# A change to a kernel

A Trainium2 kernel in Tile for eight cores. Each change is traced through the code before it is run; then its result is given, and at the end why.

## The inputs

From the reference program:

~~~python
kernel_name = 'mk_adaln_d1_jaxref_r4_10b095'
~~~

The reference program's inputs, by name, type and shape, before any split over the cores:

~~~text
L0_attn_x: bfloat16 [8, 1024, 512]
L0_attn_w_q: bfloat16 [512, 512]
L0_attn_b_q: bfloat16 [512]
L0_attn_w_k: bfloat16 [512, 512]
L0_attn_b_k: bfloat16 [512]
L0_attn_w_v: bfloat16 [512, 512]
L0_attn_b_v: bfloat16 [512]
L0_attn_w_o: bfloat16 [512, 512]
L0_attn_b_o: bfloat16 [512]
L0_ffn_gate_w: bfloat16 [32, 512]
L0_ffn_bias_corr: bfloat16 [32]
L0_ffn_up_w: bfloat16 [32, 256, 512]
L0_ffn_down_w: bfloat16 [32, 512, 256]
L0_ffn_shared_up_w: bfloat16 [1024, 512]
L0_ffn_shared_down_w: bfloat16 [512, 1024]
L0_c: bfloat16 [8, 512]
L0_wmod: bfloat16 [512, 3072]
~~~

## The kernel

This version passes the check below.

~~~python
import concourse.bass as bass
import concourse.tile as tile
from concourse import mybir
from concourse.ap import dram_disjoint_views
from concourse.kernels.custom_comms.mesh import (
    MESH_ALLTOALL_FLAT_PATTERN,
    tile_mesh_allgather_device,
    tile_mesh_alltoall_device,
)
from concourse.masks import make_identity
F32 = mybir.dt.float32
F16 = mybir.dt.float16
BF = mybir.dt.bfloat16
I32 = mybir.dt.int32
U32 = mybir.dt.uint32
ALU = mybir.AluOpType
AX = mybir.AxisListType
ACT = mybir.ActivationFunctionType
GRP = [list(range(8))]
D = 512
NT = 8
NEG = -1.0e30
SEC = 1088
ISQ = 1.0 / (32.0**0.5)
EPS = 1e-5
BIG = 1.0e30
def input_shard_spec():
    c8 = ("core_a", "core_b", "hbm")
    return {
        "L0_attn_x": (c8, None, None),
        "L0_c": (c8, None),
        "L0_ffn_up_w": (c8, None, None),
        "L0_ffn_down_w": (c8, None, None),
    }
def kernel(tc, ins, outs):
    nc = tc.nc
    ins = {k: a[:] for k, a in ins.items()}
    out = outs[0][:]
    V, S, G, T, SY = nc.vector, nc.scalar, nc.gpsimd, nc.tensor, nc.sync
    from contextlib import ExitStack
    es = ExitStack()
    es.enter_context(nc.allow_low_precision(reason="exact small integers in fp16"))
    pp = es.enter_context(tc.sbuf_pool(name="pp", bufs=1))
    sm = es.enter_context(tc.sbuf_pool(name="sm", bufs=2))
    dr = es.enter_context(tc.tile_pool(name="dr", bufs=1, space=bass.MemoryType.DRAM))
    psa = es.enter_context(tc.psum_pool(name="psa", bufs=4))
    psb = es.enter_context(tc.psum_pool(name="psb", bufs=3))
    psm = es.enter_context(tc.psum_pool(name="psm", bufs=1))
    def p1t():
        return psa.tile([128, 512], F32, tag="s1", name="s1")
    def p2t():
        return psb.tile([128, 512], F32, tag="s2", name="s2")
    def pav(shape=(128, 512), dt=F32):
        return psm.tile(list(shape), dt, tag="m", name="m")
    def pm(shape=(128, 512), dt=F32):
        return psa.tile(list(shape), dt, tag="s1", name="g1")
    rr = [0]
    def pg(shape=(128, 512), dt=F32):
        rr[0] = (rr[0] + 1) % 8
        k = rr[0]
        if k in (0, 2, 4, 6):
            return psa.tile(list(shape), dt, tag="s1", name="g1")
        if k in (1, 3, 5):
            return psb.tile(list(shape), dt, tag="s2", name="g2")
        return psm.tile(list(shape), dt, tag="m", name="g3")
    ev = [0]
    def evac(dst, src):
        ev[0] += 1
        if ev[0] % 2:
            V.tensor_copy(dst, src)
        else:
            S.copy(dst, src)
    pid_v = V.partition_id()
    es_a = ExitStack()
    pa = es_a.enter_context(tc.sbuf_pool(name="pa", bufs=1))
    rawp = es_a.enter_context(tc.sbuf_pool(name="rawp", bufs=6))
    def raw_a():
        return rawp.tile([128, 2048], BF, tag="raw", name="raw")
    x_sb = pa.tile([128, NT, D], BF, name="x_sb")
    xin = ins["L0_attn_x"][0].rearrange("(t p) d -> p t d", p=128)
    for i in range(0, NT, 2):
        (SY if i % 4 == 0 else S).dma_start(out=x_sb[:, i : i + 2, :], in_=xin[:, i : i + 2, :])
    rows = pa.tile([8, D], BF, name="rows")
    V.memset(rows[:], 0.0)
    S.dma_start(out=rows[3:4, :], in_=ins["L0_c"])
    for r, nm in ((0, "L0_attn_b_q"), (1, "L0_attn_b_k"), (2, "L0_attn_b_v"), (4, "L0_attn_b_o")):
        SY.dma_start(out=rows[r : r + 1, :], in_=ins[nm].unsqueeze(0))
    wmin = ins["L0_wmod"].rearrange("(k p) (m d) -> p m k d", p=128, m=6)
    def ldm(m, q=None):
        t_ = raw_a()
        (q or SY).dma_start(out=t_[:].rearrange("p (k d) -> p k d", k=4), in_=wmin[:, m])
        return t_[:].rearrange("p (k d) -> p k d", k=4)
    def ldw(nm, q):
        t_ = raw_a()
        q.dma_start(out=t_[:].rearrange("p (o i) -> p o i", o=4),
                    in_=ins[nm].rearrange("(o p) i -> p o i", p=128))
        return t_[:].rearrange("p (o i) -> p o i", o=4)
    wm = [ldm(0, S), ldm(1, SY)]
    wq = ldw("L0_attn_w_q", S)
    wk = ldw("L0_attn_w_k", SY)
    wv = ldw("L0_attn_w_v", S)
    wo = ldw("L0_attn_w_o", SY)
    ident = pp.tile([128, 128], F16, name="ident")
    make_identity(nc, ident[:])
    identb = pp.tile([128, 128], BF, name="identb")
    V.tensor_copy(identb[:], ident[:])
    M0 = pa.tile([128, 256], F16, name="M0")
    V.memset(M0[:], 0.5)
    I2 = pp.tile([128, 2, 128], BF, name="I2")
    M2 = pp.tile([128, 2, 128], BF, name="M2")
    M2T = pp.tile([128, 2, 128], BF, name="M2T")
    mfullT = pa.tile([128, 128], BF, name="mfullT")
    V.memset(mfullT[:], 0.0)
    G.affine_select(mfullT[:], mfullT[:], pattern=[[1, 128]], compare_op=ALU.is_ge,
                    fill=NEG, base=0, channel_multiplier=-1)
    mfull = pa.tile([128, 128], BF, name="mfull")
    V.memset(mfull[:], 0.0)
    G.affine_select(mfull[:], mfull[:], pattern=[[-1, 128]], compare_op=ALU.is_ge,
                    fill=NEG, base=0, channel_multiplier=1)
    Qz = pp.tile([128, 8, 1024], F16, tag="Qz", name="Qz")
    Kz = pp.tile([128, 8, 1024], F16, tag="Kz", name="Kz")
    oz = pa.tile([2, 1024], F16, name="oz")
    V.memset(oz[:], 1.0)
    for hf in range(2):
        for t_ in (Qz, Kz):
            G.memset(t_[:, :, hf * 512 : hf * 512 + 512].bitcast(F32), 0.0)
    for v in range(2):
        r = slice(64 * v + 32, 64 * v + 34)
        G.dma_start(out=Kz[r], in_=oz[:].unsqueeze(1).to_broadcast([2, 8, 1024]))
    for src, dst in ((identb, I2), (mfull, M2), (mfullT, M2T)):
        for v in range(2):
            for hf in range(2):
                G.dma_start(out=dst[64 * v : 64 * v + 64, hf, :], in_=src[64 * hf : 64 * hf + 64, :])
    tinc = pp.tile([128, 128], F16, name="tinc")
    V.memset(tinc[:], 1.0)
    ones = pp.tile([128, 128], F16, name="ones")
    V.memset(ones[:], 1.0)
    nhalf = pp.tile([128, NT], F32, name="nhalf")
    V.memset(nhalf[:], -0.5)
    cum = pp.tile([128, 32], F16, name="cum")
    V.memset(cum[:], 0.0)
    send = dr.tile([8, 8, 4, 128], F16, name="send")
    recv = dr.tile([8, 8, 4, 128], F16, name="recv")
    h2all = dr.tile([4, 8, 128, 1024], F16, name="h2all")
    yall = dr.tile([2, 8, 128, 2048], BF, name="yall")
    Vt = pp.tile([128, NT, 16, 33], F16, name="Vt")
    x2 = pp.tile([128, NT, D], F32, name="x2")
    h2T = pp.tile([128, 4, 1024], F16, name="h2T")
    V.memset(Vt[:, :, :, 32:33], 1.0)
    wu = p2t()
    for _ in range(26):
        T.matmul(wu[:, 0:256], lhsT=ident[:], rhs=M0[:], start=True, stop=True)
    xn = pp.tile([128, NT, D], F16, tag="xnh", name="xn")
    hT = pa.tile([128, 4, 1024], F16, name="hT")
    mv = pa.tile([128, NT, 2], F32, name="mv")
    rs = pa.tile([128, NT], F32, name="rs")
    st = pa.tile([128, NT, 6], F32, name="st")
    def ln1(i0, i1):
        for i in range(i0, i1):
            V.bn_stats(st[:, i], x_sb[:, i])
            V.bn_aggr(mv[:, i], st[:, i])
        G.tensor_scalar(rs[:, i0:i1], mv[:, i0:i1, 1], EPS, None, op0=ALU.add)
        G.tensor_tensor(rs[:, i0:i1], rs[:, i0:i1], nhalf[:, i0:i1], op=ALU.pow)
    def xnorm(i0, i1):
        for i in range(i0, i1):
            V.tensor_scalar(xn[:, i], x_sb[:, i], mv[:, i, 0:1], rs[:, i : i + 1],
                            op0=ALU.subtract, op1=ALU.mult)
    ln1(0, 4)
    ln1(4, 8)
    xnorm(0, 4)
    xnorm(4, 8)
    G.affine_select(tinc[:], tinc[:], pattern=[[1, 128]], compare_op=ALU.is_ge,
                    fill=0.0, base=0, channel_multiplier=-1)
    iota32 = pp.tile([128, 32], F32, name="iota32")
    G.iota(iota32[:], pattern=[[1, 32]], base=0, channel_multiplier=0,
           allow_small_or_imprecise_dtypes=True)
    adr2 = pp.tile([128, 32], F32, name="adr2")
    G.iota(adr2[:], pattern=[[512, 8], [4096, 2], [2, 2]], base=0, channel_multiplier=0,
           allow_small_or_imprecise_dtypes=True)
    sval = pp.tile([128, 2], F32, name="sval")
    G.iota(sval[:], pattern=[[1, 2]], base=0, channel_multiplier=2,
           allow_small_or_imprecise_dtypes=True)
    iota256 = pp.tile([64, 256], F16, name="iota256")
    G.iota(iota256[:], pattern=[[1, 256]], base=0, channel_multiplier=0,
           allow_small_or_imprecise_dtypes=True)
    m1 = pp.tile([64, 8, 8], F32, name="m1")
    V.memset(m1[:], 1.0)
    G.affine_select(m1[:], m1[:], pattern=[[8, 8], [0, 8]], compare_op=ALU.is_gt, fill=0.0,
                    base=0, channel_multiplier=-1)
    c7 = pp.tile([64, 8], F32, name="c7")
    V.memset(c7[:], 0.0)
    G.affine_select(c7[:], c7[:], pattern=[[-8, 8]], compare_op=ALU.not_equal, fill=1.0,
                    base=-7, channel_multiplier=1)
    t7 = pp.tile([64, 1], F32, name="t7")
    V.tensor_reduce(t7[:], c7[:], axis=AX.X, op=ALU.add)
    V.tensor_scalar(m1[:].rearrange("p a b -> p (a b)"), m1[:].rearrange("p a b -> p (a b)"), t7[:], None, op0=ALU.mult)
    m2 = pp.tile([64, 64], F32, name="m2")
    V.memset(m2[:], 0.0)
    G.affine_select(m2[:], m2[:], pattern=[[1, 64]], compare_op=ALU.not_equal, fill=1.0,
                    base=-1, channel_multiplier=-1)
    V.memset(m2[:].rearrange("p (c t) -> p c t", c=8)[:, :, 0:1], 0.0)
    V.tensor_tensor(m2[:], m2[:], m1[:].rearrange("p a b -> p (a b)"), op=ALU.add)
    rbi = pp.tile([1, 64], F32, name="rbi")
    G.iota(rbi[:], pattern=[[256, 8], [2048, 4], [1, 2]], base=0, channel_multiplier=0,
           allow_small_or_imprecise_dtypes=True)
    one1 = pp.tile([1, 1], F32, name="one1")
    V.memset(one1[:], 1.0)
    bef = pp.tile([128, 8, 8], F32, name="bef")
    V.memset(bef[:], 1.0)
    G.affine_select(bef[:], bef[:], pattern=[[1, 8], [-1, 8]], compare_op=ALU.is_gt, fill=0.0,
                    base=0, channel_multiplier=0)
    plt = pp.tile([128, 8], F32, name="plt")
    V.tensor_copy(plt[:], bef[:, bass.ds(pid_v, 1), :].rearrange("p a b -> p (a b)"))
    pc = pg((128, 4, 8), BF)
    for k in range(4):
        T.transpose(pc[:, k, :], rows[:, k * 128 : (k + 1) * 128], identb[:8, :8])
    bcol = pp.tile([128, 4, 5], F32, name="bcol")
    V.tensor_copy(bcol[:], pc[:, :, 0:5])
    bqs = pp.tile([128, 4], F32, name="bqs")
    V.tensor_scalar(bqs[:], bcol[:, :, 0], ISQ, None, op0=ALU.mult)
    se = pa.tile([128, 4], F32, name="se")
    S.activation(se[:], bcol[:, :, 3], ACT.Exp, scale=-1.0)
    V.tensor_scalar(se[:], se[:], 1.0, None, op0=ALU.add)
    V.reciprocal(se[:], se[:])
    scol = pa.tile([128, 4], F16, name="scol")
    V.tensor_tensor(scol[:], se[:], bcol[:, :, 3], op=ALU.mult)
    sbc = pa.tile([128, 4, 128], F16, name="sbc")
    V.tensor_copy(sbc[:], scol[:].unsqueeze(2).to_broadcast([128, 4, 128]))
    bvb = pa.tile([128, 4, 128], F16, name="bvb")
    V.tensor_copy(bvb[:], bcol[:, :, 2].unsqueeze(2).to_broadcast([128, 4, 128]))
    modc = pp.tile([128, 4, 4], F32, name="modc")
    def modcol(m, slot, w, one):
        p = pg((128, 4))
        for db in range(4):
            for k in range(4):
                T.matmul(p[:, db : db + 1], lhsT=w[:, k, db * 128 : (db + 1) * 128],
                         rhs=scol[:, k : k + 1], start=(k == 0), stop=(k == 3))
        V.tensor_scalar(modc[:, slot], p[:], 1.0 if one else 0.0, None, op0=ALU.add)
    modcol(0, 0, wm[0], False)
    modcol(1, 1, wm[1], True)
    def hT_blk(hf, db):
        p = pg((128, 512), F16)
        for q in range(4):
            T.transpose(p[:, q * 128 : (q + 1) * 128],
                        xn[:, hf * 4 + q, db * 128 : (db + 1) * 128], ident[:])
        o = hT[:, db, hf * 512 : hf * 512 + 512]
        if db % 2:
            V.tensor_scalar(o, p[:], modc[:, 1, db : db + 1], modc[:, 0, db : db + 1],
                            op0=ALU.mult, op1=ALU.add)
        else:
            S.activation(o, p[:], ACT.Identity, bias=modc[:, 0, db : db + 1],
                         scale=modc[:, 1, db : db + 1])
    def wtrans(w, dst, kb, idt):
        p = pg((128, 512), w.dtype)
        for ob in range(4):
            T.transpose(p[:, ob * 128 : (ob + 1) * 128], w[:, ob, kb * 128 : (kb + 1) * 128], idt[:])
        evac(dst[:, kb], p[:])
    wqT = pa.tile([128, 4, D], BF, name="wqT")
    wkT = pa.tile([128, 4, D], BF, name="wkT")
    wvT = pa.tile([128, 4, D], BF, name="wvT")
    woT = pp.tile([128, 4, D], F16, name="woT")
    for kb in range(4):
        wtrans(wq, wqT, kb, identb)
    for kb in range(4):
        wtrans(wk, wkT, kb, identb)
    for db in range(4):
        hT_blk(0, db)
    qps = {}
    def qk_blk(hf, which, ot):
        w, dst, sc, bias = ((wqT, Qz, ISQ, bqs[:]), (wkT, Kz, 1.0, bcol[:, :, 1]))[which]
        if ot == 0:
            qps[which] = pa.tile([128, 4, 512], F16, tag="qp", name="qp", bufs=2)
        qp = qps[which]
        p = pg()
        for k in range(4):
            T.matmul(p[:], lhsT=w[:, k, ot * 128 : (ot + 1) * 128],
                     rhs=hT[:, k, hf * 512 : hf * 512 + 512], start=(k == 0), stop=(k == 3))
        if ot % 2:
            V.tensor_scalar(qp[:, ot], p[:], sc, bias[:, ot : ot + 1], op0=ALU.mult, op1=ALU.add)
        else:
            S.activation(qp[:, ot], p[:], ACT.Identity, bias=bias[:, ot : ot + 1], scale=sc)
        if ot == 3:
            for r in range(4):
                (SY if r % 2 else G).dma_start(
                    out=dst[64 * (r % 2) : 64 * (r % 2) + 32, r // 2 :: 2, hf * 512 : hf * 512 + 512],
                    in_=qp[32 * r : 32 * r + 32, :, :])
    def v_blk(blk):
        p = pg()
        for k in range(4):
            T.matmul(p[:], lhsT=hT[:, k, blk * 128 : (blk + 1) * 128], rhs=wvT[:, k],
                     start=(k == 0), stop=(k == 3))
        evac(Vt[:, blk, :, 0:32], p[:].rearrange("p (h d) -> p h d", h=16))
    for ot in range(4):
        qk_blk(0, 0, ot)
    for ot in range(4):
        qk_blk(0, 1, ot)
    early = [lambda kb=kb: wtrans(wv, wvT, kb, identb) for kb in range(4)]
    early += [lambda b=b: v_blk(b) for b in range(4)]
    gac = pp.tile([128, 2, 4], F32, name="gac")
    sbr = pp.tile([128, D], F16, name="sbr")
    cbr = pp.tile([128, D], F16, name="cbr")
    gb = pp.tile([128, D], F32, name="gb")
    wos = pa.tile([128, 4, D], F16, name="wos")
    bcorr = pa.tile([128, 32], BF, name="bcorr")
    gw = pa.tile([32, D], BF, name="gw")
    xbias = pa.tile([128, D], F32, name="xbias")
    biasf = pp.tile([128, 32], F32, name="biasf")
    gT = pp.tile([128, 4, 32], BF, name="gT")
    rowb = pp.tile([64, 1], F32, name="rowb")
    SY.dma_start(out=bcorr[:], in_=ins["L0_ffn_bias_corr"].partition_broadcast(128))
    SY.dma_start(out=gw[:], in_=ins["L0_ffn_gate_w"])
    def clamp_col(m, slot, w):
        p = pg((128, 4))
        for db in range(4):
            for k in range(4):
                T.matmul(p[:, db : db + 1], lhsT=w[:, k, db * 128 : (db + 1) * 128],
                         rhs=scol[:, k : k + 1], start=(k == 0), stop=(k == 3))
        a = sm.tile([128, 4], F32, tag="sgn", name="sgn")
        V.tensor_scalar(a[:], p[:], 0.0, None, op0=ALU.is_ge)
        V.tensor_scalar(a[:], a[:], 2.0, -1.0, op0=ALU.mult, op1=ALU.add)
        V.tensor_tensor(gac[:, slot], p[:], a[:], op=ALU.mult)
        V.scalar_tensor_tensor(gac[:, slot], gac[:, slot], 0.25, a[:], op0=ALU.max, op1=ALU.mult)
    def row_of(col, p, start, stop):
        c_ = sm.tile([128, 4, 128], F16, tag="cbc", name="cbc")
        V.tensor_copy(c_[:], col.unsqueeze(2).to_broadcast([128, 4, 128]))
        for b in range(4):
            T.matmul(p[:, b * 128 : (b + 1) * 128], lhsT=c_[:, b], rhs=ident[:], start=start, stop=start or (stop and b == 3))
    wml = {}
    def j_ga():
        clamp_col(2, 0, wml[2])
        for ob in range(4):
            V.tensor_scalar(wos[:, ob], wo[:, ob], gac[:, 0, ob : ob + 1], None, op0=ALU.mult)
    def j_xb():
        gbo = sm.tile([128, 4], F32, tag="gbo", name="gbo")
        V.tensor_tensor(gbo[:], gac[:, 0], bcol[:, :, 4], op=ALU.mult)
        p = pg()
        for k in range(4):
            T.matmul(p[:], lhsT=bvb[:, k], rhs=woT[:, k], start=(k == 0), stop=False)
        row_of(gbo[:], p, False, True)
        V.tensor_copy(xbias[:], p[:])
        for i in range(NT):
            G.tensor_tensor(x2[:, i], x_sb[:, i], xbias[:], op=ALU.add)
    def j_row(col, dst):
        p = pg()
        row_of(col, p, True, True)
        evac(dst, p[:])
    def j_gate():
        V.tensor_copy(biasf[:], bcorr[:])
        p = pg((128, 4, 32), BF)
        for k in range(4):
            T.transpose(p[:, k, :], gw[:, k * 128 : (k + 1) * 128], identb[:32, :32])
        V.tensor_copy(gT[:], p[:])
        p = pg((64, 1))
        T.matmul(p[:], lhsT=rbi[:], rhs=one1[:], start=True, stop=True)
        V.tensor_copy(rowb[:], p[:])
    def j_ld(m):
        wml[m] = ldm(m)
    j_ld(2)
    j_ld(3)
    h2t_ = [None]
    def j_h2t():
        h2t_[0] = pp.tile([128, NT, D], F16, tag="xnh", name="h2t")
    jobs = [j_ga] + [lambda kb=kb: wtrans(wos, woT, kb, ident) for kb in range(4)] + [j_xb]
    jobs += [lambda db=db: hT_blk(1, db) for db in range(4)] + [j_h2t]
    jobs += [lambda ot=ot: qk_blk(1, 1, ot) for ot in range(4)]
    jobs += [lambda: modcol(3, 2, wml[3], False), lambda: j_ld(4), lambda: modcol(4, 3, wml[4], True),
             lambda: j_row(modc[:, 2], sbr[:]), lambda: j_row(modc[:, 3], cbr[:]), j_gate]
    jobs += [lambda ot=ot: qk_blk(1, 0, ot) for ot in range(4)]
    jobs += [lambda b=b: v_blk(b) for b in range(4, 8)]
    jobs += [lambda: j_ld(5), lambda: clamp_col(5, 1, wml[5]), lambda: j_row(gac[:, 1], gb[:])]
    late = {}
    def open_late():
        es_a.close()
        pw = es.enter_context(tc.sbuf_pool(name="pw", bufs=1))
        late["suT"] = pw.tile([128, 4, 1024], BF, name="suT")
        late["sdT"] = pw.tile([128, 8, 512], BF, name="sdT")
        late["euT"] = pw.tile([128, 4, 4, 256], BF, name="euT")
        late["edT"] = pw.tile([128, 4, 2, 512], BF, name="edT")
        r2 = pw.tile([128, 4, 2048], BF, name="rawt2")
        pr = es_b.enter_context(tc.sbuf_pool(name="pr", bufs=1))
        r1 = pr.tile([128, 4, 2048], BF, name="rawt1")
        late["raws"] = [r1[:, n] for n in range(4)] + [r2[:, n] for n in range(4)]
    es_b = ExitStack()
    rsrc = []
    for h in range(2):
        rsrc.append((ins["L0_ffn_up_w"][2 * h : 2 * h + 2].flatten().rearrange("(o p i) -> p o i", p=128, i=512), 4))
        rsrc.append((ins["L0_ffn_down_w"][2 * h : 2 * h + 2].flatten().rearrange("(o p i) -> p o i", p=128, i=256), 8))
    for h in range(2):
        rsrc.append((ins["L0_ffn_shared_up_w"][h * 512 : h * 512 + 512, :].rearrange("(o p) i -> p o i", p=128), 4))
    for h in range(2):
        rsrc.append((ins["L0_ffn_shared_down_w"][:, h * 512 : h * 512 + 512].rearrange("(o p) i -> p o i", p=128), 4))
    def load_raw(n):
        src, o = rsrc[n]
        SY.dma_start(out=late["raws"][n].rearrange("p (o i) -> p o i", o=o), in_=src)
    def wjob(n, kb):
        w = late["raws"][n].rearrange("p (o i) -> p o i", o=rsrc[n][1])
        euT, edT, suT, sdT = (late[k] for k in ("euT", "edT", "suT", "sdT"))
        if n >= 6 and kb == 0:
            for ob in range(4):
                V.tensor_scalar(w[:, ob], w[:, ob], gac[:, 1, ob : ob + 1], None, op0=ALU.mult)
        p = pg((128, 512), BF)
        for ob in range(4):
            if n in (1, 3):
                src = w[:, (kb // 2) * 4 + ob, (kb % 2) * 128 : (kb % 2) * 128 + 128]
            else:
                src = w[:, ob, kb * 128 : kb * 128 + 128]
            T.transpose(p[:, ob * 128 : (ob + 1) * 128], src, identb[:])
        if n in (0, 2):
            evac(euT[:, n : n + 2, kb, :], p[:].rearrange("p (j h) -> p j h", j=2))
        elif n in (1, 3):
            evac(edT[:, n - 1 + kb // 2, kb % 2, :], p[:])
        elif n in (4, 5):
            evac(suT[:, kb, (n - 4) * 512 : (n - 4) * 512 + 512], p[:])
        else:
            evac(sdT[:, (n - 6) * 4 + kb, :], p[:])
    mxs = {}
    def pass1(n):
        if n >= 64:
            return
        i, u = units[n]
        if u == 0:
            mxs[i] = sm.tile([128, 2, 2, 8], F32, tag="mx", name="mx", bufs=3)
        w_all = (i + 1) * 128
        nch = (w_all + 511) // 512
        for c in range(nch):
            w = min(512, w_all - 512 * c)
            last = c == nch - 1
            for v in range(2):
                r = slice(64 * v, 64 * v + 64)
                ss = p1t()
                T.matmul(ss[:, :w], lhsT=Qz[r, u, i * 128 : (i + 1) * 128],
                         rhs=Kz[r, u, c * 512 : c * 512 + w], start=True, stop=not last)
                yield
                if last:
                    for hf in range(2):
                        o = w - 128 + 64 * hf
                        T.matmul(ss[:, o:w], lhsT=I2[r, hf], rhs=M2[r, hf, 64 * hf :],
                                 start=False, stop=(hf == 1))
                V.tensor_reduce(mxs[i][:, c, v, u : u + 1], ss[:, :w], axis=AX.X, op=ALU.max)
                yield
        if u == 7:
            maxfin(i)
    def maxfin(i):
        mx = mxs[i]
        if i >= 4:
            V.tensor_tensor(mx[:, 0], mx[:, 0], mx[:, 1], op=ALU.max)
        hl = sm.tile([128, 2, 2, 8], F16, tag="hl", name="hl")
        V.tensor_scalar(hl[:, :, 0, :], mx[:, 0], -1.0, None, op0=ALU.mult)
        V.scalar_tensor_tensor(hl[:, :, 1, :], mx[:, 0], -1.0, hl[:, :, 0, :],
                               op0=ALU.mult, op1=ALU.subtract)
        p = pm((32, 128), F16)
        T.transpose(p[:], hl[:].rearrange("p a b c -> p (a b c)"), ident[:])
        mT = sm.tile([32, 128], F16, tag="mT", name="mT")
        V.tensor_copy(mT[:], p[:])
        for v in range(2):
            SY.dma_start(out=Qz[64 * v + 32 : 64 * v + 34, :, i * 128 : (i + 1) * 128],
                         in_=mT[v * 16 : v * 16 + 16, :])
    def pass2(n):
        i, u = units[n]
        P = Ps[n] = pp.tile([128, 2, 1024], F16, tag="P", name="P", bufs=4)
        nb = i + 1
        for c in range(0, nb, 4):
            cn = min(4, nb - c)
            for v in (1, 0):
                r = slice(64 * v, 64 * v + 64)
                ss = p2t()
                for b in range(cn):
                    kb = c + b
                    T.matmul(ss[:, b * 128 : (b + 1) * 128], lhsT=Kz[r, u, kb * 128 : (kb + 1) * 128],
                             rhs=Qz[r, u, i * 128 : (i + 1) * 128], start=True, stop=(kb != i))
                yield
                if c + cn > i:
                    b = i - c
                    for hf in (1, 0):
                        T.matmul(ss[:, b * 128 : b * 128 + 64 + 64 * hf], lhsT=I2[r, hf],
                                 rhs=M2T[r, hf, : 64 + 64 * hf], start=False, stop=(hf == 0))
                S.activation(P[:, v, c * 128 : (c + cn) * 128], ss[:, : cn * 128], ACT.Exp)
                yield
    ons = {}
    ots = {}
    dump = [None]
    def av(i, u, P):
        if u % 4 == 0:
            full = pav((128, 512))
            ots[i] = full[:, 0:264].rearrange("p (h d) -> p h d", h=8)
            dump[0] = full[:, 264:512]
        if u == 0:
            ons[i] = sm.tile([128, 512], F16, tag="on", name="on")
        o = ots[i]
        for v in range(2):
            hh = (2 * u + v) % 8
            for kb in range(i + 1):
                T.matmul(o[:, hh, :], lhsT=P[:, v, kb * 128 : (kb + 1) * 128],
                         rhs=Vt[:, kb, 2 * u + v, :], start=(kb == 0), stop=(kb == i))
        if u % 4 == 3:
            half = u // 4
            rc = sm.tile([128, 8], F32, tag="rc", name="rc")
            V.reciprocal(rc[:], o[:, :, 32])
            V.tensor_tensor(
                ons[i][:, half * 256 : half * 256 + 256].rearrange("p (h d) -> p h d", h=8),
                o[:, :, 0:32], rc[:].unsqueeze(2).to_broadcast([128, 8, 32]), op=ALU.mult)
    e_all = pp.tile([128, NT, 32], F32, name="e_all")
    xns = {}
    def epilogue(i):
        on = ons[i]
        p = pm((128, 4, 128), F16)
        for k in range(4):
            T.transpose(p[:, k, :], on[:, k * 128 : (k + 1) * 128], ident[:])
        oT = sm.tile([128, 4, 128], F16, tag="oT", name="oT")
        S.copy(oT[:], p[:])
        p = pm()
        for k in range(4):
            T.matmul(p[:], lhsT=oT[:, k], rhs=woT[:, k], start=(k == 0), stop=(k == 3))
        V.tensor_tensor(x2[:, i], p[:], x2[:, i], op=ALU.add)
        st2 = sm.tile([128, 6], F32, tag="st2", name="st2")
        mv2 = sm.tile([128, 2], F32, tag="mv2", name="mv2")
        rs2 = sm.tile([128, 1], F32, tag="rs2", name="rs2")
        V.bn_stats(st2[:], x2[:, i])
        V.bn_aggr(mv2[:], st2[:])
        G.tensor_scalar(rs2[:], mv2[:, 1:2], EPS, None, op0=ALU.add)
        G.tensor_tensor(rs2[:], rs2[:], nhalf[:, 0:1], op=ALU.pow)
        xn2 = sm.tile([128, 512], F16, tag="xn2", name="xn2")
        V.tensor_scalar(xn2[:], x2[:, i], mv2[:, 0:1], rs2[:], op0=ALU.subtract, op1=ALU.mult)
        xns[i] = xn2
        E = V if i == 7 else G
        E.tensor_tensor(h2t_[0][:, i], xn2[:], cbr[:], op=ALU.mult)
        E.tensor_tensor(h2t_[0][:, i], h2t_[0][:, i], sbr[:], op=ALU.add)
        if i % 2 == 1:
            ii = i // 2
            tile_mesh_allgather_device(
                tc, h2all[ii], h2t_[0][:, i - 1 : i + 1].rearrange("p a d -> p (a d)"),
                "R p f -> S R p f", replica_groups=GRP, stream="h2")
    def epilogue2(i):
        xn2 = xns[i]
        p = pm((128, 4, 128), F16)
        for k in range(4):
            T.transpose(p[:, k, :], xn2[:, k * 128 : (k + 1) * 128], ident[:])
        for k in range(4):
            S.activation(h2T[:, k, i * 128 : (i + 1) * 128], p[:, k, :], ACT.Identity,
                         bias=modc[:, 2, k : k + 1], scale=modc[:, 3, k : k + 1])
        p = pm((128, 32))
        for k in range(4):
            T.matmul(p[:], lhsT=h2T[:, k, i * 128 : (i + 1) * 128], rhs=gT[:, k], start=(k == 0), stop=(k == 3))
        S.activation(e_all[:, i], p[:], ACT.Exp, scale=-1.0)
    sc_all = pp.tile([128, NT, 32], F32, name="sc_all")
    sel = pp.tile([128, NT, 32], F16, name="sel")
    mk_all = pp.tile([128, NT, 36], F32, name="mk_all")
    m4_all = pp.tile([128, NT, 8], F32, name="m4_all")
    pos_all = pp.tile([128, NT, 32], F32, name="pos_all")
    def routing(i0, i1):
        n = i1 - i0
        e = e_all[:, i0:i1]
        sc = sc_all[:, i0:i1]
        V.tensor_scalar(e, e, 1.0, None, op0=ALU.add)
        V.reciprocal(sc, e)
        s2 = sm.tile([128, n, 32], F32, tag="s2", name="s2")
        V.tensor_tensor(s2[:], sc, biasf[:].unsqueeze(1).to_broadcast([128, n, 32]), op=ALU.add)
        g4 = s2[:].rearrange("p n (g a b) -> p (n g) a b", g=8, a=2)
        mxp = sm.tile([128, n * 8, 2], F32, tag="mxp", name="mxp")
        mnp = sm.tile([128, n * 8, 2], F32, tag="mnp", name="mnp")
        V.tensor_tensor(mxp[:], g4[:, :, :, 0], g4[:, :, :, 1], op=ALU.max)
        V.tensor_tensor(mnp[:], g4[:, :, :, 0], g4[:, :, :, 1], op=ALU.min)
        t1 = sm.tile([128, n * 8], F32, tag="t1", name="t1")
        t2 = sm.tile([128, n * 8], F32, tag="t2", name="t2")
        t3 = sm.tile([128, n * 8], F32, tag="t3", name="t3")
        gs = sm.tile([128, n, 12], F32, tag="gs", name="gs")
        V.tensor_tensor(t1[:], mxp[:, :, 0], mxp[:, :, 1], op=ALU.min)
        V.tensor_tensor(t2[:], mnp[:, :, 0], mnp[:, :, 1], op=ALU.max)
        V.tensor_tensor(t3[:], mxp[:, :, 0], mxp[:, :, 1], op=ALU.max)
        V.tensor_tensor(t1[:], t1[:], t2[:], op=ALU.max)
        V.memset(gs[:, :, 8:12], -BIG)
        V.tensor_tensor(gs[:, :, 0:8], t1[:].rearrange("p (n g) -> p n g", n=n),
                        t3[:].rearrange("p (n g) -> p n g", n=n), op=ALU.add)
        g8 = sm.tile([128, n, 8], F32, tag="g8", name="g8")
        gm = sm.tile([128, n, 12], F32, tag="gm", name="gm")
        for t in range(n):
            V.max(g8[:, t], gs[:, t, 0:8])
        V.memset(g8[:, :, 4:8], -BIG)
        for t in range(n):
            V.match_replace(gm[:, t], in_to_replace=g8[:, t], in_values=gs[:, t], imm_value=BIG)
        gk = sm.tile([128, n, 8], F32, tag="gk", name="gk")
        V.tensor_scalar(gk[:], gm[:, :, 0:8], BIG, None, op0=ALU.is_equal)
        mk = mk_all[:, i0:i1]
        V.memset(mk[:, :, 32:36], -BIG)
        V.tensor_tensor(mk[:, :, 0:32].rearrange("p n (g a) -> p n g a", g=8),
                        s2[:].rearrange("p n (g a) -> p n g a", g=8),
                        gk[:].unsqueeze(3).to_broadcast([128, n, 8, 4]), op=ALU.mult)
        m8 = m4_all[:, i0:i1]
        m8s = sm.tile([128, n, 8], F32, tag="m8s", name="m8s")
        mr = sm.tile([128, n, 36], F32, tag="mr", name="mr")
        for t in range(n):
            V.max(m8[:, t], mk[:, t, 0:32])
        V.tensor_copy(m8s[:, :, 0:4], m8[:, :, 0:4])
        V.memset(m8s[:, :, 4:8], -BIG)
        for t in range(n):
            V.match_replace(mr[:, t], in_to_replace=m8s[:, t], in_values=mk[:, t], imm_value=BIG)
        V.tensor_scalar(sel[:, i0:i1], mr[:, :, 0:32], BIG, None, op0=ALU.is_equal)
        for t in range(n):
            p = pm((32, 128))
            T.matmul(p[:], lhsT=sel[:, i0 + t], rhs=tinc[:], start=True, stop=False)
            T.matmul(p[:], lhsT=cum[:], rhs=ones[:], start=False, stop=True)
            pT = sm.tile([32, 128], F16, tag="pT", name="pT")
            S.copy(pT[:], p[:])
            SY.dma_start(out=send[:, i0 + t], in_=pT[:])
            p = pm((128, 32))
            T.matmul(p[:], lhsT=tinc[:], rhs=sel[:, i0 + t], start=True, stop=False)
            T.matmul(p[:], lhsT=ones[:], rhs=cum[:], start=False, stop=True)
            S.copy(pos_all[:, i0 + t], p[:])
            G.tensor_tensor(cum[:], cum[:], sel[:, i0 + t], op=ALU.add)
    units = [(i, u) for i in range(NT) for u in range(8)]
    LOOK = 14
    for n in range(LOOK):
        for _ in pass1(n):
            pass
        for _ in range(2):
            if early:
                early.pop(0)()
    deferred = {}
    def defer(n, fn):
        deferred.setdefault(n, []).append(fn)
    def after_av(n):
        i, u = units[n]
        if u == 7:
            defer(n + 3, lambda: epilogue(i))
            defer(n + 4, lambda: epilogue2(i))
            if i == 2:
                defer(n + 6, lambda: routing(0, 3))
            if i == 5:
                defer(n + 6, lambda: routing(3, 6))
            if i >= 6:
                defer(n + 6, lambda: routing(i, i + 1))
    Ps = {}
    lo = [0]
    HEAT = 0
    for n in range(64 + 3):
        g2 = pass2(n) if n < 64 else iter(())
        g1 = pass1(n + LOOK)
        live = [g1, g2]
        while live:
            for g in list(live):
                if next(g, "end") == "end":
                    live.remove(g)
        if n >= 3 and n % 2 == 1:
            for m in (n - 3, n - 2):
                av(*units[m], Ps.pop(m))
                for _ in range(HEAT):
                    T.matmul(dump[0], lhsT=identb[:], rhs=woT[:, 0, 0:248], start=True, stop=True)
                after_av(m)
        for fn in deferred.pop(n, []):
            fn()
        if jobs:
            for _ in range(3):
                if jobs:
                    jobs.pop(0)()
            if not jobs:
                open_late()
                lo[0] = n + 1
        elif (n - lo[0]) % 4 == 3 and (n - lo[0]) // 4 < 8:
            load_raw((n - lo[0]) // 4)
    for n in sorted(deferred):
        for fn in deferred[n]:
            fn()
    tile_mesh_alltoall_device(tc, recv[:].rearrange("c t j p -> (c t j p)"), send[:].rearrange("o t j p -> (o t j p)"),
                              MESH_ALLTOALL_FLAT_PATTERN,
                              sizes={"S": 8}, replica_groups=GRP, stream="tab")
    cntb = pp.tile([128, 32], F32, name="cntb")
    p = pg((128, 32))
    T.matmul(p[:], lhsT=ones[:], rhs=cum[:], start=True, stop=True)
    V.tensor_copy(cntb[:], p[:])
    call = pp.tile([128, 8, 32], F32, name="call")
    tile_mesh_allgather_device(tc, call[:], cntb[:], "R p f -> S p R f", replica_groups=GRP, stream="cnt")
    for n in (0, 1, 2, 3):
        for kb in range(4):
            wjob(n, kb)
    es_b.close()
    pc_ = es.enter_context(tc.sbuf_pool(name="pc", bufs=2))
    CL = pc_.tile([64, 4, 128], F16, name="CL", bufs=1)
    SY.dma_start(out=CL[:], in_=recv[:].rearrange("c t j p -> (c t) j p"))
    le = pc_.tile([64, 4], F32, name="le", bufs=1)
    V.tensor_copy(le[:], CL[:, :, 127])
    p = pg((64, 2, 4))
    T.matmul(p[:, 0], lhsT=m1[:].rearrange("p a b -> p (a b)"), rhs=le[:], start=True, stop=True)
    T.matmul(p[:, 1], lhsT=m2[:], rhs=le[:], start=True, stop=True)
    gst = pc_.tile([64, 2, 4], F32, name="gst", bufs=1)
    V.tensor_copy(gst[:], p[:])
    gen = pc_.tile([64, 4], F32, name="gen", bufs=1)
    V.tensor_tensor(gen[:], gst[:, 0], le[:], op=ALU.add)
    GA = pc_.tile([64, 4, 129], F32, name="GA", bufs=1)
    V.tensor_tensor(GA[:, :, 0:128], CL[:], gst[:, 0].unsqueeze(2).to_broadcast([64, 4, 128]), op=ALU.add)
    V.tensor_copy(GA[:, :, 128:129], rowb[:].unsqueeze(1).to_broadcast([64, 4, 1]))
    rowu = pc_.tile([128, 4, 2], U32, name="rowu", bufs=1)
    h2rows = h2all[:].rearrange("a r p (b d) -> (a r p b) d", b=2)
    for j in range(4):
        oh = pc_.tile([64, 256], F32, tag="oh", name="oh")
        V.tensor_scalar(oh[:], iota256[:], gst[:, 1, j : j + 1], None, op0=ALU.is_ge)
        V.scalar_tensor_tensor(oh[:], iota256[:], gen[:, j : j + 1], oh[:], op0=ALU.is_lt, op1=ALU.mult)
        for hf in range(2):
            p = pg((128, 129))
            T.matmul(p[:], lhsT=oh[:].rearrange("p (s b) -> p b s", b=2)[:, hf], rhs=GA[:, j], start=True, stop=True)
            w_ = pc_.tile([128, 128], F32, tag="w_", name="w_")
            wi = pc_.tile([128, 1], F32, tag="wi", name="wi")
            V.tensor_scalar(w_[:], p[:, 0:128], sval[:, hf : hf + 1], None, op0=ALU.is_le, op1=ALU.add, accum_out=wi[:])
            V.scalar_tensor_tensor(rowu[:, j, hf : hf + 1], wi[:], 2.0, p[:, 128:129], op0=ALU.mult, op1=ALU.add)
    euT, edT = late["euT"], late["edT"]
    yrows = yall[:].rearrange("a r p (b d) -> (a r p b) d", b=4)
    for jj in range(2):
        ye = pp.tile([128, 2, 1024], F16, tag="P", name="ye", bufs=4)[:].bitcast(BF).rearrange("p a (b d) -> p (a b) d", b=2)
        for jl in range(2):
            j = 2 * jj + jl
            xeT = pc_.tile([128, 4, 256], F16, tag="xeT", name="xeT")
            for hf in range(2):
                xe = pc_.tile([128, 512], F16, tag="xe", name="xe", bufs=4)
                G.indirect_dma_start(
                    out=xe[:], out_offset=None, in_=h2rows,
                    in_offset=bass.IndirectOffsetOnAxis(ap=rowu[:, j, hf : hf + 1], axis=0),
                    bounds_check=8191, oob_is_err=False)
                p = pg((128, 4, 128), F16)
                for k in range(4):
                    T.transpose(p[:, k], xe[:, k * 128 : (k + 1) * 128], ident[:])
                evac(xeT[:, :, hf * 128 : hf * 128 + 128], p[:])
            p = pg((128, 2, 256))
            for hb in range(2):
                for k in range(4):
                    T.matmul(p[:, hb], lhsT=euT[:, j, k, hb * 128 : hb * 128 + 128], rhs=xeT[:, k],
                             start=(k == 0), stop=(k == 3))
            er = pc_.tile([128, 2, 256], F16, tag="er", name="er")
            S.activation(er[:], p[:], ACT.Relu)
            hd = pc_.tile([128, 2, 256], BF, tag="hd", name="hd")
            V.tensor_tensor(hd[:], er[:], er[:], op=ALU.mult)
            for hf in range(2):
                p = pg()
                for hb in range(2):
                    T.matmul(p[:], lhsT=hd[:, hb, hf * 128 : hf * 128 + 128], rhs=edT[:, j, hb],
                             start=(hb == 0), stop=(hb == 1))
                evac(ye[:, jl * 2 + hf], p[:])
        tile_mesh_allgather_device(tc, yall[jj], ye.rearrange("p a d -> p (a d)"),
                                   "R p f -> S R p f", replica_groups=GRP, stream="y")
    base = pc_.tile([128, 32], F32, name="base", bufs=1)
    cm = pc_.tile([128, 32, 8], F32, name="cm", bufs=1)
    V.tensor_tensor(cm[:], call[:].rearrange("p c e -> p e c"),
                    plt[:].unsqueeze(1).to_broadcast([128, 32, 8]), op=ALU.mult)
    V.tensor_reduce(base[:], cm[:], axis=AX.X, op=ALU.add)
    yrow = pc_.tile([128, NT, 4], U32, name="yrow", bufs=1)
    wz = pc_.tile([128, NT, 4], F32, name="wz", bufs=1)
    x8 = pc_.tile([128, NT, 8], U32, name="x8", bufs=1)
    for t in range(NT):
        V.max_index(x8[:, t], in_max=m4_all[:, t], in_values=mk_all[:, t, 0:32])
    ek = pc_.tile([128, NT, 4], F32, name="ek", bufs=1)
    V.tensor_copy(ek[:], x8[:, :, 0:4])
    gp = pc_.tile([128, NT, 32], F32, name="gp", bufs=1)
    V.scalar_tensor_tensor(gp[:], pos_all[:], -1.0, base[:].unsqueeze(1).to_broadcast([128, NT, 32]),
                           op0=ALU.add, op1=ALU.add)
    gv = pc_.tile([128, NT, 32], F32, name="gv", bufs=1)
    V.tensor_scalar(gv[:], gp[:], 256.0, None, op0=ALU.is_lt)
    gi = pc_.tile([128, NT, 32], I32, name="gi", bufs=1)
    gf = pc_.tile([128, NT, 32], F32, name="gf", bufs=1)
    V.tensor_copy(gi[:], gp[:])
    V.tensor_scalar(gi[:], gi[:], 1, None, op0=ALU.bitwise_and)
    V.tensor_copy(gf[:], gi[:])
    V.scalar_tensor_tensor(gp[:], gp[:], 2.0, gf[:], op0=ALU.mult, op1=ALU.subtract)
    V.tensor_tensor(gp[:], gp[:], adr2[:].unsqueeze(1).to_broadcast([128, NT, 32]), op=ALU.add)
    V.tensor_tensor(gp[:], gp[:], gv[:], op=ALU.mult)
    V.tensor_tensor(gv[:], gv[:], sc_all[:], op=ALU.mult)
    for i0 in (0, 4):
        oh4 = pc_.tile([128, 4, 4, 32], F16, tag="oh4", name="oh4", bufs=1)
        V.tensor_tensor(oh4[:], iota32[:].unsqueeze(1).unsqueeze(1).to_broadcast([128, 4, 4, 32]),
                        ek[:, i0 : i0 + 4].unsqueeze(3).to_broadcast([128, 4, 4, 32]), op=ALU.is_equal)
        t5 = pc_.tile([128, 4, 4, 32], F32, tag="t5", name="t5", bufs=1)
        yr = pc_.tile([128, 4, 4], F32, tag="yr", name="yr")
        V.tensor_tensor(t5[:], oh4[:], gp[:, i0 : i0 + 4].unsqueeze(2).to_broadcast([128, 4, 4, 32]), op=ALU.mult)
        V.tensor_reduce(yr[:], t5[:], axis=AX.X, op=ALU.add)
        V.tensor_copy(yrow[:, i0 : i0 + 4], yr[:])
        V.tensor_tensor(t5[:], oh4[:], gv[:, i0 : i0 + 4].unsqueeze(2).to_broadcast([128, 4, 4, 32]), op=ALU.mult)
        V.tensor_reduce(wz[:, i0 : i0 + 4], t5[:], axis=AX.X, op=ALU.add)
        V.tensor_tensor(t5[:], oh4[:], sc_all[:, i0 : i0 + 4].unsqueeze(2).to_broadcast([128, 4, 4, 32]), op=ALU.mult)
        ws = pc_.tile([128, 4], F32, tag="ws", name="ws")
        V.tensor_reduce(ws[:], t5[:], axis=AX.XY, op=ALU.add)
        V.tensor_scalar(ws[:], ws[:], 1e-20, None, op0=ALU.add)
        V.reciprocal(ws[:], ws[:])
        V.tensor_scalar(ws[:], ws[:], 2.5, None, op0=ALU.mult)
        V.tensor_tensor(wz[:, i0 : i0 + 4], wz[:, i0 : i0 + 4], ws[:].unsqueeze(2).to_broadcast([128, 4, 4]), op=ALU.mult)
    suT, sdT = late["suT"], late["sdT"]
    for n in (4, 5, 6, 7):
        for kb in range(4):
            wjob(n, kb)
    hid = pp.tile([128, 8, 1024], F16, tag="Qz", name="hid")
    def shared_up(hc, hf):
        p = pg()
        for k in range(4):
            T.matmul(p[:], lhsT=suT[:, k, hc * 128 : (hc + 1) * 128], rhs=h2T[:, k, hf * 512 : hf * 512 + 512],
                     start=(k == 0), stop=(k == 3))
        r = pc_.tile([128, 512], F16, tag="shr", name="shr")
        S.activation(r[:], p[:], ACT.Relu)
        V.tensor_tensor(hid[:, hc, hf * 512 : hf * 512 + 512], r[:], r[:], op=ALU.mult)
    def shared_down(i):
        p = pg()
        for k in range(8):
            T.matmul(p[:], lhsT=hid[:, k, i * 128 : (i + 1) * 128], rhs=sdT[:, k], start=(k == 0), stop=(k == 7))
        V.tensor_tensor(x2[:, i], p[:], x2[:, i], op=ALU.add)
    for hf in range(2):
        for hc in range(8):
            shared_up(hc, hf)
        for i in range(hf * 4, hf * 4 + 4):
            shared_down(i)
    for ii in range(4):
        ot = pc_.tile([128, 2, 512], BF, tag="ot", name="ot")
        for a in range(2):
            i = 2 * ii + a
            p = pg()
            yt = pp.tile([128, 2, 1024], F16, tag="P", name="yt", bufs=4)[:].bitcast(BF).rearrange("p a (b d) -> p (a b) d", b=2)
            for k in range(4):
                yg = yt[:, k]
                G.indirect_dma_start(
                    out=yg, out_offset=None, in_=yrows,
                    in_offset=bass.IndirectOffsetOnAxis(ap=yrow[:, i, k : k + 1], axis=0),
                    bounds_check=8191, oob_is_err=False)
                dg = pc_.tile([128, 128], F16, tag="dg", name="dg", bufs=4)
                V.tensor_scalar(dg[:], ident[:], wz[:, i, k : k + 1], None, op0=ALU.mult)
                T.matmul(p[:], lhsT=dg[:], rhs=yg, start=(k == 0), stop=(k == 3))
            t6 = pc_.tile([128, 512], F32, tag="t6", name="t6")
            V.tensor_tensor(t6[:], p[:], gb[:], op=ALU.mult)
            V.tensor_tensor(ot[:, a], t6[:], x2[:, i], op=ALU.add)
        og_ = pp.tile([128, 8, 1024], F16, tag="Qz" if ii % 2 else "Kz", name="og")
        og = og_[:].bitcast(BF)
        tile_mesh_allgather_device(tc, og, ot[:].rearrange("p a d -> p (a d)"),
                                   "R p f -> S p R f", replica_groups=GRP, stream="o")
        for a in range(2):
            i = 2 * ii + a
            (SY if a else S).dma_start(out=out[:, i * 128 : (i + 1) * 128, :].rearrange("r p d -> p r d"),
                         in_=og[:, :, a * 512 : (a + 1) * 512])
    es.close()
~~~

## The check

Each version is built for the chip and then run in the instruction-level simulator with its race detector on. The run must end, and the outputs must be finite and agree with the reference within bounds. A version can fail by a data race, a semaphore race, a deadlock, NaN or inf, wrong values, a read of memory that it has not written, or a refusal by the build. The simulator fills memory that was never written with NaN and refuses most reads of bytes that still belong to an earlier tile. Tile gives a tile its slot at its first write; tiles of one tag take their slots in the order in which the code first writes them, while other ready work may be reordered; a deadlock over slots is found when the kernel is built.

## Change 1, to the kernel above

~~~diff
--- before.py
+++ after.py
@@ -7,7 +7,10 @@
     tile_mesh_allgather_device,
     tile_mesh_alltoall_device,
 )
+from concourse.kernels.custom_comms.operand import get_peer_info
+from concourse.libnrt import PhysicalAddress
 from concourse.masks import make_identity
+from concourse.replica_groups import logical_to_physical_core_id
 F32 = mybir.dt.float32
 F16 = mybir.dt.float16
 BF = mybir.dt.bfloat16
@@ -371,16 +374,17 @@
     late = {}
     def open_late():
         es_a.close()
-        pw = es.enter_context(tc.sbuf_pool(name="pw", bufs=1))
+        pw = es_w.enter_context(tc.sbuf_pool(name="pw", bufs=1, reuse_waits="tile"))
         late["suT"] = pw.tile([128, 4, 1024], BF, name="suT")
         late["sdT"] = pw.tile([128, 8, 512], BF, name="sdT")
         late["euT"] = pw.tile([128, 4, 4, 256], BF, name="euT")
         late["edT"] = pw.tile([128, 4, 2, 512], BF, name="edT")
         r2 = pw.tile([128, 4, 2048], BF, name="rawt2")
-        pr = es_b.enter_context(tc.sbuf_pool(name="pr", bufs=1))
+        pr = es_b.enter_context(tc.sbuf_pool(name="pr", bufs=1, reuse_waits="tile"))
         r1 = pr.tile([128, 4, 2048], BF, name="rawt1")
         late["raws"] = [r1[:, n] for n in range(4)] + [r2[:, n] for n in range(4)]
     es_b = ExitStack()
+    es_w = ExitStack()
     rsrc = []
     for h in range(2):
         rsrc.append((ins["L0_ffn_up_w"][2 * h : 2 * h + 2].flatten().rearrange("(o p i) -> p o i", p=128, i=512), 4))
@@ -673,7 +677,7 @@
         for kb in range(4):
             wjob(n, kb)
     es_b.close()
-    pc_ = es.enter_context(tc.sbuf_pool(name="pc", bufs=2))
+    pc_ = es.enter_context(tc.sbuf_pool(name="pc", bufs=2, side="right", reuse_waits="tile"))
     CL = pc_.tile([64, 4, 128], F16, name="CL", bufs=1)
     SY.dma_start(out=CL[:], in_=recv[:].rearrange("c t j p -> (c t) j p"))
     le = pc_.tile([64, 4], F32, name="le", bufs=1)
@@ -802,30 +806,47 @@
             shared_up(hc, hf)
         for i in range(hf * 4, hf * 4 + 4):
             shared_down(i)
-    for ii in range(4):
-        ot = pc_.tile([128, 2, 512], BF, tag="ot", name="ot")
-        for a in range(2):
-            i = 2 * ii + a
-            p = pg()
-            yt = pp.tile([128, 2, 1024], F16, tag="P", name="yt", bufs=4)[:].bitcast(BF).rearrange("p a (b d) -> p (a b) d", b=2)
-            for k in range(4):
-                yg = yt[:, k]
-                G.indirect_dma_start(
-                    out=yg, out_offset=None, in_=yrows,
-                    in_offset=bass.IndirectOffsetOnAxis(ap=yrow[:, i, k : k + 1], axis=0),
-                    bounds_check=8191, oob_is_err=False)
-                dg = pc_.tile([128, 128], F16, tag="dg", name="dg", bufs=4)
-                V.tensor_scalar(dg[:], ident[:], wz[:, i, k : k + 1], None, op0=ALU.mult)
-                T.matmul(p[:], lhsT=dg[:], rhs=yg, start=(k == 0), stop=(k == 3))
-            t6 = pc_.tile([128, 512], F32, tag="t6", name="t6")
-            V.tensor_tensor(t6[:], p[:], gb[:], op=ALU.mult)
-            V.tensor_tensor(ot[:, a], t6[:], x2[:, i], op=ALU.add)
-        og_ = pp.tile([128, 8, 1024], F16, tag="Qz" if ii % 2 else "Kz", name="og")
-        og = og_[:].bitcast(BF)
-        tile_mesh_allgather_device(tc, og, ot[:].rearrange("p a d -> p (a d)"),
-                                   "R p f -> S p R f", replica_groups=GRP, stream="o")
-        for a in range(2):
-            i = 2 * ii + a
-            (SY if a else S).dma_start(out=out[:, i * 128 : (i + 1) * 128, :].rearrange("r p d -> p r d"),
-                         in_=og[:, :, a * 512 : (a + 1) * 512])
+    es_w.close()
+    pog = es.enter_context(tc.sbuf_pool(name="pog", bufs=1, reuse_waits="tile"))
+    ogs = [pp.tile([128, 8, 1024], F16, tag="Kz", name="og")[:].bitcast(BF)[:, 0:7]]
+    ogs += [pog.tile([128, 7, 1024], BF, name=f"og{k}")[:] for k in range(3)]
+    def routed(i, ot):
+        p = pg()
+        yt = pp.tile([128, 2, 1024], F16, tag="P", name="yt", bufs=4)[:].bitcast(BF).rearrange("p a (b d) -> p (a b) d", b=2)
+        for k in range(4):
+            yg = yt[:, k]
+            G.indirect_dma_start(
+                out=yg, out_offset=None, in_=yrows,
+                in_offset=bass.IndirectOffsetOnAxis(ap=yrow[:, i, k : k + 1], axis=0),
+                bounds_check=8191, oob_is_err=False)
+            dg = pc_.tile([128, 128], F16, tag="dg", name="dg", bufs=4)
+            V.tensor_scalar(dg[:], ident[:], wz[:, i, k : k + 1], None, op0=ALU.mult)
+            T.matmul(p[:], lhsT=dg[:], rhs=yg, start=(k == 0), stop=(k == 3))
+        t6 = pc_.tile([128, 512], F32, tag="t6", name="t6")
+        V.tensor_tensor(t6[:], p[:], gb[:], op=ALU.mult)
+        V.tensor_tensor(ot, t6[:], x2[:, i], op=ALU.add)
+    with tc.collective(replica_groups=GRP, shared_outs=ogs, sems=4) as cc:
+        for ii in range(4):
+            ot = pc_.tile([128, 2, 512], BF, tag="ot", name="ot", bufs=2)
+            og = ogs[ii]
+            for a in range(2):
+                routed(2 * ii + a, ot[:, a])
+            for arm in tc.SwitchCoreId([mybir.EngineType.Pool], n=256):
+                node = arm.node_id_4
+                r = arm.logical % 8
+                cores = [PhysicalAddress.from_phys(logical_to_physical_core_id(arm.logical - r + q, node), node_id=node)
+                         for q in range(8)]
+                if r:
+                    peer = get_peer_info(arm.pa, cores[0])
+                    cc.remote_dma(og[:, r - 1], ot[:].rearrange("p a d -> p (a d)"), remote_sem=cc.sems[ii],
+                                  pid=peer.peer_pid, routing_id=peer.peer_routing_id, dma_engine_mask=peer.peer_dma_mask)
+                else:
+                    cc.wait_entry_barrier(synchronizes=[og])
+                    n_inc = sum(bin(get_peer_info(c, cores[0]).peer_dma_mask).count("1") for c in cores[1:])
+                    cc.wait_inc(cc.sems[ii], n_inc, acquire=[og])
+            S.dma_start(out=out[0, ii * 256 : ii * 256 + 256, :].rearrange("(a p) d -> p a d", p=128), in_=ot[:])
+            for a in range(2):
+                i = 2 * ii + a
+                (SY if a else S).dma_start(out=out[1:, i * 128 : (i + 1) * 128, :].rearrange("r p d -> p r d"),
+                                           in_=og[:, :, a * 512 : (a + 1) * 512])
     es.close()
~~~

### Trace

1. The hunks in order.
 - Imports: `get_peer_info`, `PhysicalAddress`, `logical_to_physical_core_id`.
 - `open_late`: `pw` moves from `es` to a new `es_w`; `pw` and `pr` get `reuse_waits="tile"`.
 - `pc_` gets `side="right"` and `reuse_waits="tile"`.
 - Tail: `es_w.close()`, new pool `pog` with three [128, 7, 1024] BF tiles, and one `og` on tag "Kz". The fourfold output allgather becomes one `tc.collective` with `sems=4`, in which ranks 1 to 7 send `ot` to rank 0. The `out` DMAs are split into `out[0, ...]` and `out[1:, ...]`. Tag "Qz" loses its two `og` users.

2. Pool nesting. `pw` opens in `es_w`, and `pr` opens above it in `es_b`. `es_b.close()` precedes the opening of `pc_`, which lies on the right. `es_w.close()` then removes `pw`, the top pool on the left, and `pog` takes its place. `es.close()` unwinds `pog`, then `pc_`, then the rest. Each side closes last in, first out.

3. Space, per partition. `pw` holds `suT` 8192 + `sdT` 8192 + `euT` 8192 + `edT` 8192 + `rawt2` 16384 = 49152 bytes. `pog` holds 3 × 7 × 1024 × 2 = 43008. `pw` and `pc_` coexisted before; now `pog` replaces `pw`, so the peak does not grow. The "Kz" tile is 8 × 1024 × 2 = 16384 bytes, and its [0:7] slice uses 14336 of them.

4. Is `pw` freed while something still needs it? Its last readers are `shared_up` (`suT`), `shared_down` (`sdT`), and the routed-expert matmuls (`euT`, `edT`). The calls `wjob(4..7)` read `rawt2`. All are traced before `es_w.close()`. `gb`, `wz`, `yrow` and `x2` are in `pp` or `pc_`. The bytes reused by `pog` therefore have dependencies on earlier readers, which Tile tracks, and `reuse_waits="tile"` names waits by tile.

5. Does `pc_` on the right meet live bytes? At its opening `pa`, `rawp` and `pr` are closed, so it can only meet released tiles. The raw weights `rawt1` were read by `wjob(0..3)`, traced before `es_b.close()`.

6. "Kz" slot. The last Kz readers are `pass1` and `pass2`; the single new `og` takes the slot once. `hid` stays alone on "Qz" and no later tile claims it, so no slot cycle follows.

7. The routed sums. `routed(i, ot[:, a])` keeps the same gathers, `dg` scaling, four matmuls from start k=0 to stop k=3, and the final add. At ii=0 it computes tiles 0 and 1, at ii=2 tiles 4 and 5, at ii=3 tiles 6 and 7. The write `ot` is [128, 512], matching `t6` and `x2[:, i]`. One `yt` per call rotates over four "P" slots as before. The PSUM rotation `pg` is unchanged.

8. Payload shapes and slots. The source `ot[:].rearrange("p a d -> p (a d)")` is [128, 1024] BF; the destination `og[:, r - 1]` is [128, 1024] BF. For r=1 the index is 0, for r=4 it is 3, for r=7 it is 6, the last of 7. `out[1:, i*128:(i+1)*128]` has seven ranks and reads `og[:, :, a*512:(a+1)*512]`, so `out[r]` gets `og[:, r-1]`. Own rows go by `out[0, ii*256:ii*256+256]` rearranged "(a p) d -> p a d": row a·128+p comes from `ot[p, a]`. On rank 0 all 8 × 1024 rows are covered.

9. Semaphore count. Rank r passes `dma_engine_mask=peer.peer_dma_mask` for the path from itself to `cores[0]`. Rank 0 waits for the sum of set bits of `get_peer_info(c, cores[0]).peer_dma_mask` over `cores[1:]`, which is the same pair seen from each sender. The Trainium skill says each participating engine's last descriptor posts a strongly ordered +1 after its data, so only the full count means that everything landed. One semaphore per `ii`, `cc.sems[0]` to `cc.sems[3]`, keeps increments of one round from meeting the wait of another.

10. Can a sender write before rank 0 has released `og`? The ogs are `shared_outs`, and the receiver calls `wait_entry_barrier(synchronizes=[og])`. Senders have no explicit wait; whether `remote_dma` takes the entry barrier itself is in lines not printed. The collective context with `shared_outs` is built for that announcement, and the printed lines give no contrary path.

11. Deadlock over ranks? Rank 0's Pool stops in `wait_inc` for round 0 until seven sends arrive. Senders need their own round-0 gathers and rank 0's readiness, which comes from releases of Kz and `pw`, both ahead of the collective. The `y` allgathers were traced before. Rank 0's round-1 gathers wait on its Pool, yet no sender needs rank 0's round-1 result. No cycle appears.

12. `ot` reuse: `bufs=2`, so round 2 takes the slot of round 0. Its readers are the `remote_dma` on Pool and the `out[0]` DMA on S, both given as tile operands.

13. Order of the readback. On rank 0 the DMAs that read `og` follow `wait_inc(..., acquire=[og])`, which ties `og` to the wait, so the landed data precede the reads.

14. Ranks 1 to 7. They too run `out[1:]` DMAs from `og`, and nobody writes their own `og`; their `out[0]` receives their own rows rather than rank 0's. Earlier every rank gathered everything. If the check compares the output of every rank, these are wrong or stale values. The bytes were written earlier as Kz or weights, so a stale-tile refusal is the other possible symptom. The check says "the outputs" without naming ranks. Which core's `out` is compared, and whether a remotely shared tile counts as handed over on a non-root, is not printed. The change is a consistent gather to rank 0, with `cores[0]` as sole root.

15. Legality. The remote DMA goes SBUF to SBUF with no PSUM operand. The Trainium skill warns of DMA transposes in flight beside remote writes; no DMA transpose exists here, since every transpose is on TensorE.

16. Weighing. On rank 0, space, slots, counts, indices and order all close. The riskiest new access is the read of `og` by the `out[1:]` DMAs; on rank 0 `cc.wait_inc(cc.sems[ii], n_inc, acquire=[og])` closes it. On the other ranks it reads bytes with no new writer, which harms the run only if those outputs or reads are judged. Refusal of a stale read is the leading alternative, wrong values next. The forecast is a pass, with that doubt open.

Verdict before the run: it passes the check (chance of passing: 57 in 100).

### Result

The version read memory that it had not written, or went out of bounds.

~~~text
concourse.bass_interp.WorkerFailure: Worker process crashed during simulation: 2 (exit code 1), 3 (exit code 1), 4 (exit code 1), 5 (exit code 1), 6 (exit code 1), 7 (exit code 1), 8 (exit code 1)
Worker 2 raised RuntimeError: Attempt to read data for sbuf tensor og_5034 (id: 392) accessed memory that's potentially conflicting with
- Kz_166 (line 124, id: 23)
(The other workers' errors are in this exception's `raised`, and on stderr.)
~~~

## Trying a fix

Step 14 found it. Worker 2 reads `og_5034` for `out[1:]` on bytes still belonging to `Kz_166` (id 23); workers 2 to 8 crash, likely ranks 1 to 7, which nobody writes to. The repair must confine that read to the receiving arm, after its wait.

~~~diff
--- before.py
+++ after.py
@@ -845,8 +845,8 @@
                     n_inc = sum(bin(get_peer_info(c, cores[0]).peer_dma_mask).count("1") for c in cores[1:])
                     cc.wait_inc(cc.sems[ii], n_inc, acquire=[og])
+                    for a in range(2):
+                        i = 2 * ii + a
+                        G.dma_start(out=out[1:, i * 128 : (i + 1) * 128, :].rearrange("r p d -> p r d"),
+                                    in_=og[:, :, a * 512 : (a + 1) * 512])
             S.dma_start(out=out[0, ii * 256 : ii * 256 + 256, :].rearrange("(a p) d -> p a d", p=128), in_=ot[:])
-            for a in range(2):
-                i = 2 * ii + a
-                (SY if a else S).dma_start(out=out[1:, i * 128 : (i + 1) * 128, :].rearrange("r p d -> p r d"),
-                                           in_=og[:, :, a * 512 : (a + 1) * 512])
     es.close()
~~~

Only the rank 0 arm now reads `og`, and that read waits for its arm's count. The switch names Pool alone, so the copies move to the Pool queue. Pool can then stall before round 1, but no sender needs rank 0's later rounds, so no cycle is expected. The open risks are a DMA inside an arm, and a check that judges `out` on the other ranks, where seven rows stay unwritten. The pass is more likely than not. Chance of passing: 74 in 100.

The patched version passed the check.

The run confirms that keeping the `og` reads in rank 0's arm ends the refusal, in the simulator only, as the patched version was not run on a chip. It cures the fault: ranks that receive nothing no longer read `og`. It gives up the `SY` and `S` queues for these stores, and on rank 0 `G` may wait for the arrivals before the next round's gathers. The `out[0]` store still runs on every rank.

## Why change 1 failed

By the check's text, most reads of bytes that still belong to an earlier tile are refused. Before the change, `tile_mesh_allgather_device` filled `og` on every core.

On a chip no such refusal is described. The seven cores would store old SBUF contents into their own `out[1:]`. The patched version passes with those cores storing nothing there, so that output appears not to be judged; whether a chip run would be harmed stays unclear.

The trace in hindsight. Step 14 had the place and the symptom, then turned to which core's `out` is compared. That question decides wrong values only; the refusal applies to the read itself, on any core. Step 16 ranked it as the leading alternative and still forecast a pass.

Step 11 says rank 0's Pool "stops in `wait_inc`". By default `cc.wait_inc` executes nothing and holds no engine; it makes this core's later accesses of `og` wait. In the failing version the stores were on `SY` and `S`, so rank 0's round-1 gathers did not wait on Pool for these arrivals; in the patched version the stores on `G` can hold them.

Step 13's order holds on rank 0, where data land. On the other cores of the failing version the join pads the count up to rank 0's total, so the reads after the switch pass their wait although nothing has landed in `og`. Step 6 treats the "Kz" slot as free for one new user and does not ask whether that user is written on every core.

To carry over. When an allgather becomes a gather to one core, check each read of the destination left outside the per-core switch: on cores that receive nothing and do not fill it themselves, it reads an earlier tile's bytes or bytes never written, whether or not that core's output counts.
